# A change to a kernel

A Trainium2 kernel in raw Bass. Each change is traced through the code before it is run; then its result is given, and at the end why.

## The inputs

The reference program's inputs, by name, type and shape:

~~~text
L0_attn_x: float32 [1, 4096, 256]
L0_attn_ln1_g: float32 [256]
L0_attn_ln1_b: float32 [256]
L0_attn_Wqkv: float32 [256, 768]
L0_attn_bqkv: float32 [768]
L0_attn_Wo: float32 [256, 256]
L0_attn_bo: float32 [256]
L0_attn_ln2_g: float32 [256]
L0_attn_ln2_b: float32 [256]
L0_attn_W1: float32 [256, 1024]
L0_attn_b1: float32 [1024]
L0_attn_W2: float32 [1024, 256]
L0_attn_b2: float32 [256]
L0_ffn_rw: float32 [8, 256]
L0_ffn_rb: float32 [8]
L0_ffn_w1: float32 [8, 256, 1024]
L0_ffn_b1: float32 [8, 1024]
L0_ffn_w2: float32 [8, 1024, 256]
L0_ffn_b2: float32 [8, 256]
L0_ffn_sw1: float32 [256, 1024]
L0_ffn_sb1: float32 [1024]
L0_ffn_sw2: float32 [1024, 256]
L0_ffn_sb2: float32 [256]
~~~

## The kernel

This version passes the check below. Parts that the changes do not touch are left out, as marked.

~~~python
import numpy as np
import concourse.bass as bass
from concourse import mybir
from contextlib import ExitStack
F32, BF16, I32 = mybir.dt.float32, mybir.dt.bfloat16, mybir.dt.int32
F32R = mybir.dt.float32r
ACT, ALU, AX = mybir.ActivationFunctionType, mybir.AluOpType, mybir.AxisListType
P = 128
N, D = 4096, 256
H, HD = 16, 16
F, E = 1024, 8
NT = N // P
CH = 512
NC = N // CH
TPC = CH // P
EPS = 1e-5
def root_steps(nc, dve, made, out, var, root, t):
    sem, n = made
    steps = (lambda: nc.vector.reciprocal(out, root),
# ... lines 20 to 23 left out
    for step in steps:
# ... lines 25 to 28 left out
def product(nc, out, lhs, rhs, pick_l, pick_r, n, ready=None):
    terms = [(b, l, r) for b in range(n) for l, r in ((0, 0), (0, 1), (1, 0))]
    for at, (b, l, r) in enumerate(terms):
        if ready and (l, r) == (0, 0):
            ready(b)
        mm = nc.tensor.matmul(out, pick_l(lhs[l], b), pick_r(rhs[r], b), start=(at == 0), stop=(at == len(terms) - 1))
    return mm
def project_tokens(nc, io, scratch, keep):
    x, wqkv, rwT = io["x"], io["wqkv"], io["rwT"]
    with ExitStack() as ctx:
        sb = lambda name, shape, dt=F32: ctx.enter_context(nc.sbuf_tensor("proj_" + name, shape, dt))
        sem = lambda name: ctx.enter_context(nc.semaphore("proj_" + name))
        X = XN = keep["XN"]
        XNs = sb("XNs", [P, TPC, D])
        XNN = sb("XNN", [P, TPC, D])
        XT = sb("XT", [P, 2, CH])
# ... lines 45 to 47 left out
        RW = sb("RW", [P, 2, E])
# ... lines 49 to 55 left out
        QS = sb("QS", [P, 2, 2 * D])
        QR = sb("QR", [P, TPC, 2 * D])
# ... lines 58 to 68 left out
        WRAW = [flat(buf)[:, 0:3 * D] for buf in (QS, YS)]
# ... lines 70 to 85 left out
        ps = ctx.enter_context(nc.psum_tensor("psA", [P, 8, CH], F32))
        TB, QKB, VB, QTB = 0, 2, 4, 6
# ... lines 88 to 99 left out
        consts, first_part = sem("consts"), sem("first_part")
        x_in = [sem(f"x_in{c}") for c in range(NC // 2)]
        xv = x.rearrange("o (t p) d -> p (o t) d", p=P)
        with nc.Block() as block:
            @block.sync
            def _(sp):
                for c in range(NC):
                    sp.dma_start(X[:, TPC * c:TPC * (c + 1), :], xv[:, TPC * c:TPC * (c + 1), :]).then_inc(x_in[c // 2], 16)
                for dst, src in ((WRAW[0], wqkv[0:P, :]),
# ... lines 109 to 112 left out
                                 (BQ[:, :], io["bqkv"].rearrange("(a n) -> a n", a=1).broadcast_to([P, 3 * D])),
                                 (RB[:, :], io["rb"].rearrange("(a n) -> a n", a=1).broadcast_to([P, E])),
# ... lines 115 to 117 left out
                                 (SB2[:, :], io["sb2"].rearrange("(a n) -> a n", a=1).broadcast_to([P, D]))):
# ... lines 119 to 121 left out
                for buf, half in ((QB, 0), (QC, 1)):
                    sp.dma_start(buf[:, :, :].rearrange("p a b -> p (a b)").rearrange("p (f d) -> p f d", d=D),
                                 io["sw2"].rearrange("(h f p) d -> h p f d", p=P, h=2)[half, :, :, :]).then_inc(s2_in, 16)
                with sp.Fori(0, NC) as c:
# ... lines 126 to 138 left out
                sp.wait_ge(y_out, 16 * (NC + 1))
                for half in range(2):
                    sp.wait_ge(v_out[half], 16 * (NT // 2 + 1))
                for u in range(4):
                    sp.wait_ge(p_out[u], 16 * (NC + 1))
            @block.gpsimd
            def _(pool):
                nc.gpsimd.memset(ident[:, :], 0.0).then_inc(consts, 1)
                nc.gpsimd.memset(VA[:, :, :, :], 0.0).then_inc(consts, 1)
                pool.wait_ge(consts, 2)
                nc.gpsimd.affine_select(out=ident[:, :], in_=ident[:, :], compare_op=ALU.not_equal, fill=1.0,
                                        base=0, pattern=[[-1, P]], channel_multiplier=1).then_inc(va_ok, 1)
# ... lines 151 to 155 left out
                with pool.Fori(0, NC) as c:
                    for j in range(TPC):
                        pool.wait_ge(qk_biased, TPC * c + j + 1)
                        pool.wait_ge(rotated, TPC * c + j + 1)
                        nc.gpsimd.tensor_tensor(
                            QC[:, j % 2, :].rearrange("p (h d) -> p h d", d=HD),
                            QB[:, j % 2, :].rearrange("p (h d) -> p h d", d=HD),
                            COS[:, bass.ds(TPC * c + j, 1), :].broadcast_to([P, 2 * H, HD]), ALU.mult).then_inc(cosed, 1)
            @block.vector
            def _(dve):
# ... lines 166 to 172 left out
                for c in range(NC):
                    dve.wait_ge(x_in[c // 2], 32)
                    for t in range(TPC * c, TPC * (c + 1)):
                        nc.vector.bn_stats(ST[:, t, :], X[:, t, :]).then_inc(stats, 1)
# ... lines 177 to 183 left out
                for t in range(NT):
                    nc.vector.tensor_scalar(XN[:, t, :], X[:, t, :], MV[:, t, 0:1], R1[:, t:t + 1],
# ... lines 186 to 200 left out
                def rotate(c, j):
                    dve.wait_ge(cosed, TPC * c + j + 1)
                    dve.wait_ge(sined, 2 * (TPC * c + j + 1))
                    nc.vector.tensor_tensor(QR[:, j, :], QC[:, j % 2, :], QS[:, j % 2, :], ALU.add).then_inc(rotated, 1)
# ... lines 205 to 215 left out
                with dve.Fori(0, NC) as c:
                    for j in range(TPC):
# ... lines 218 to 232 left out
                        qs = QS[:, j % 2, :].rearrange("p (h d) -> p h d", d=HD)
                        for lo, hi in ((0, HD // 2), (HD // 2, 0)):
                            nc.vector.tensor_tensor(qs[:, :, lo:lo + HD // 2], qb[:, :, hi:hi + HD // 2],
                                                    SIN[:, bass.ds(TPC * c + j, 1), lo:lo + HD // 2].broadcast_to([P, 2 * H, HD // 2]),
# ... lines 237 to 255 left out
            def _(act):
# ... lines 257 to 286 left out
                with act.Fori(0, NC) as c:
                    stage_first((c + 1) % NC * TPC)
                    stage_second((c + 1) % NC * TPC)
# ... lines 290 to 300 left out
            def _(pe):
                def transposes(c, hidden):
                    for v, (src, need) in enumerate(((XNs, 1), (XNN, 5))):
                        pe.wait_ge(chunk_in, 5 * c + need)
                        for k in range(2):
                            if hidden is not None:
                                pe.wait_ge(h_act, hidden - 3 + 2 * v + k)
                            for j in range(TPC):
                                mm = nc.tensor.transpose(ps[:, TB + 2 * v + k, j * P:(j + 1) * P], src[:, j, k * P:(k + 1) * P], ident[:, :])
                            mm.then_inc(xposed, 1)
# ... lines 311 to 315 left out
                with pe.Fori(0, NC) as c:
                    pe.wait_ge(xt_ready, 4 * c + 4)
                    pe.wait_ge(nx_lo, 2 * (c + 1))
                    for j in range(TPC):
                        tok = slice(j * P, (j + 1) * P)
# ... lines 321 to 330 left out
                        for k in range(2):
                            mm = nc.tensor.matmul(ps[:, VB + j % 2, D:D + E], XT[:, k, tok], RW[:, k, :], start=(k == 0), stop=(k == 1))
                        mm.then_inc(v_ps, 1)
# ... lines 334 to 343 left out
                    for j in range(TPC):
                        pe.wait_ge(low_made, 4 * c + j + 1)
                        for i in range(TPC):
                            if j == 0:
                                pe.wait_ge(rotated, TPC * c + i + 3)
                            mm = nc.tensor.transpose(ps[:, QTB + j % 2, i * P:(i + 1) * P], QR[:, i, j * P:(j + 1) * P], ident[:, :])
                        mm.then_inc(qt_ps, 1)
# ... lines 351 to 357 left out
def routing(nc, ctx, scratch, keep, ps):
    CAP = N // E
    sb = lambda name, shape, dt=F32: ctx.enter_context(nc.sbuf_tensor("route_" + name, shape, dt))
    sem = lambda name: ctx.enter_context(nc.semaphore("route_" + name))
# ... lines 362 to 376 left out
    R = [sb(f"R{i}", [P, NT]) for i in range(2)]
# ... lines 378 to 384 left out
    consts, cum, link, ohb, slots, sent = sem("r_consts"), sem("r_cum"), sem("r_link"), sem("r_ohb"), sem("r_slots"), sem("r_sent")
    zeroed, zeroed_row = sem("r_zeroed"), sem("r_zeroed_row")
    over_t = lambda ap: ap.rearrange("p (a e) -> p a e", a=1).broadcast_to([P, NT, E])
    over_e = lambda ap: ap.rearrange("p (t a) -> p t a", a=1).broadcast_to([P, NT, E])
# ... lines 389 to 392 left out
    def constants(pool):
        nc.gpsimd.memset(tri[:, :], 1.0).then_inc(consts, 1)
        nc.gpsimd.memset(ones[:, :], 1.0).then_inc(consts, 1)
        nc.gpsimd.memset(ZR[:, :], 0.0).then_inc(zeroed_row, 1)
        pool.wait_ge(consts, 2)
        nc.gpsimd.affine_select(out=tri[:, :], in_=tri[:, :], compare_op=ALU.is_gt, fill=0.0, base=0,
                                pattern=[[1, P]], channel_multiplier=-1).then_inc(consts, 1)
        nc.gpsimd.iota(TOKI[:, :], pattern=[[P, NT]], base=0, channel_multiplier=1).then_inc(consts, 1)
# ... lines 401 to 405 left out
                                         in_=keep["XN"][:, t, :], in_offset=None).then_inc(sent, 16)
        pool.wait_ge(sent, 16 * NT)
    def count(pe):
        for i in range(2):
            pe.wait_ge(ohb, i + 1)
            pe.wait_ge(consts, 4)
            rhs = OHB[:, i, :, :].rearrange("p t e -> p (t e)")
            nc.tensor.matmul(ps[:, 2 * i, 0:NT * E], tri[:, :], rhs, start=True, stop=True).then_inc(cum, 1)
            nc.tensor.matmul(ps[:, 2 * i + 1, 0:NT * E], ones[:, :], rhs, start=True, stop=True).then_inc(cum, 1)
    def choose(dve):
        v = nc.vector
        made = [0]
        def link_up(ins):
            made[0] += 1
            ins.then_inc(link, 1)
            dve.wait_ge(link, made[0])
        def first_of(logits, i):
            link_up(v.tensor_reduce(M[:, :], logits[:, :, :], AX.X, ALU.max))
            link_up(v.tensor_tensor(A[:, :, :], logits[:, :, :], over_e(M[:, :]), ALU.is_equal))
            link_up(v.tensor_tensor(A[:, :, :], A[:, :, :], over_t(W8[:, :]), ALU.mult))
            link_up(v.tensor_reduce(R[i][:, :], A[:, :, :], AX.X, ALU.max))
            link_up(v.tensor_tensor(OH[i][:, :, :], A[:, :, :], over_e(R[i][:, :]), ALU.is_equal))
        def places(i, out):
            psv = lambda b: ps[:, b, 0:NT * E].rearrange("p (t e) -> p t e", e=E)
            dve.wait_ge(cum, 2 * (i + 1))
            link_up(v.tensor_copy(B[:, :, :], psv(2 * i + 1)))
            for e in range(E):
                link_up(v.tensor_tensor_scan(INC[:, :, e], ONE[:, :], B[:, :, e], 0.0, ALU.mult, ALU.add))
            link_up(v.tensor_tensor(B[:, :, :], INC[:, :, :], B[:, :, :], ALU.subtract))
            link_up(v.tensor_tensor(POS[:, :, :], psv(2 * i), B[:, :, :], ALU.add))
        for e in range(E):
            link_up(v.memset(W8[:, e:e + 1], float(E - e)))
        link_up(v.memset(ONE[:, :], 1.0))
        first_of(LG, 0)
        v.tensor_copy(OHB[:, 0, :, :], OH[0][:, :, :]).then_inc(ohb, 1)
        link_up(v.scalar_tensor_tensor(B[:, :, :], OH[0][:, :, :], BIG, LG[:, :, :], ALU.mult, ALU.add))
        first_of(B, 1)
        places(0, POS)
        link_up(v.tensor_tensor(A[:, :, :], OH[0][:, :, :], POS[:, :, :], ALU.mult))
        link_up(v.tensor_reduce(PT1[:, :], A[:, :, :], AX.X, ALU.add))
        link_up(v.tensor_scalar(KEPT[:, :], PT1[:, :], float(CAP), None, ALU.is_lt))
        link_up(v.tensor_scalar(USED[:, :], INC[:, NT - 1, :], float(CAP), None, ALU.min))
        link_up(v.tensor_scalar(OVF[:, :], KEPT[:, :], -1.0, 1.0, ALU.mult, ALU.add))
        v.tensor_tensor(OHB[:, 1, :, :], OH[1][:, :, :], over_e(OVF[:, :]), ALU.mult).then_inc(ohb, 1)
        places(1, POS)
        link_up(v.tensor_tensor(A[:, :, :], POS[:, :, :], over_t(USED[:, :]), ALU.add))
        link_up(v.tensor_tensor(A[:, :, :], A[:, :, :], OH[1][:, :, :], ALU.mult))
        link_up(v.tensor_reduce(PT2[:, :], A[:, :, :], AX.X, ALU.add))
        link_up(v.tensor_scalar(T2[:, :], PT2[:, :], float(CAP), None, ALU.is_lt))
        link_up(v.tensor_tensor(T2[:, :], T2[:, :], OVF[:, :], ALU.mult))
        link_up(v.tensor_tensor(FB[:, :], OVF[:, :], T2[:, :], ALU.subtract))
        for r, pos, gate, out in ((R[0], PT1, KEPT, S1), (R[1], PT2, T2, S2)):
            link_up(v.tensor_scalar(out[:, :], r[:, :], -float(CAP), float(N), ALU.mult, ALU.add))
            link_up(v.tensor_tensor(out[:, :], out[:, :], pos[:, :], ALU.add))
            link_up(v.tensor_tensor(out[:, :], out[:, :], gate[:, :], ALU.mult))
        dve.wait_ge(consts, 4)
        link_up(v.tensor_copy(TOK[:, :], TOKI[:, :]))
        link_up(v.tensor_scalar(TOK[:, :], TOK[:, :], float(N), None, ALU.add))
        link_up(v.tensor_tensor(TOK[:, :], TOK[:, :], FB[:, :], ALU.mult))
        link_up(v.tensor_tensor(S1[:, :], S1[:, :], S2[:, :], ALU.add))
        link_up(v.tensor_tensor(S1[:, :], S1[:, :], TOK[:, :], ALU.add))
        link_up(v.tensor_copy(SLOT[:, :], S1[:, :]))
        link_up(v.tensor_scalar(S1[:, :], S1[:, :], float(N - 1), None, ALU.min))
        link_up(v.tensor_copy(TAKE[:, :], S1[:, :]))
        link_up(v.tensor_scalar(KEPT[:, :], FB[:, :], -1.0, 1.0, ALU.mult, ALU.add))
        dve.sem_inc(slots, 1)
    return zero_places, constants, send_rows, count, choose, zeroed_row, ZR
HG = 4
NG = H // HG
TILE = P // 2
MROW, MROWS = 32, 4
TERMS = ((0, 0, 0), (HD, 0, 1), (MROW + MROWS, 1, 0))
KROWS = HD * len(TERMS) + MROWS
BIG = -1e30
def key_blocks(c):
    full = [(kb, 0) for kb in range(TPC * c + 1)]
    short = [(TPC * c + r, r) for r in reversed(range(1, TPC))]
    order = []
    for at, unit in enumerate(full):
        order.append(unit)
# ... lines 486 to 496 stand in the diff
        upto.append([])
        for k, (_, r) in enumerate(units[i]):
            room = min(room, 1.0) + PACE * (TPC - r) / TPC
            while at < end(i + 1 + AHEAD) and room >= cost[at]:
                room -= cost[at]
                at += 1
            if k >= len(units[i]) - 3:
                at = max(at, end(i + 2))
            if (i, k) == (LS - 1, len(units[i]) - 1):
                at = end(LS + AHEAD)
            upto[i].append(at)
    return upto
def attend(nc, io, scratch, keep):
    qk = scratch["qkp"].rearrange("s (w g b t d) n -> s w g t d b n", w=2, g=NG, b=2, t=2)
    vv = scratch["v"].rearrange("(t p) (g n) -> g p t n", p=P, g=NG)
    ao = scratch["ao"].rearrange("(g h d) n -> g h d n", g=NG, h=HG)
    den = scratch["den"].rearrange("(g h) n -> g h n", g=NG)
# ... lines 514 to 520 stand in the diff
    s_base = [1 + sum(2 * len(u) + 1 for u in units[:i]) for i in range(LS + 1)]
    u_base = [sum(len(u) for u in units[:i]) for i in range(LS + 1)]
    j_base = [sum(len(j) for j in jobs[:i]) for i in range(LS + 1)]
    ahead = [(m, n) for m in range(LS + AHEAD) for n in range(len(jobs[m % LS]))]
    upto = max_pass_pace(steps, units, jobs, j_base)
    RING = 3
    rows_at = lambda i: len(units[i]) - 2
    s_of = lambda i, k, pair: s_base[i] + 2 * k + pair + (1 if k > rows_at(i) else 0)
    s_rows = lambda i: s_base[i] + 2 * (rows_at(i) + 1)
    with ExitStack() as ctx:
        sb = lambda name, shape, dt=F32: ctx.enter_context(nc.sbuf_tensor("attn_" + name, shape, dt))
        sem = lambda name: ctx.enter_context(nc.semaphore("attn_" + name))
# ... lines 533 to 547 stand in the diff
        kv_in = [[sem(f"kv{w}_in{c}") for c in range(NC)] for w in range(2)]
        rows_set, early, consts, masks, ones_made, ones_in, stepped = sem("rows_set"), sem("early"), sem("consts"), sem("masks"), sem("ones_made"), sem("ones_in"), sem("stepped")
        scored, expd, pv_done, ou_ready = sem("scored"), sem("expd"), sem("pv_done"), sem("ou_ready")
        maxed, reduced, negmax, mparts = sem("maxed"), sem("reduced"), sem("negmax"), sem("mparts")
        ou_out = [sem("ou_out0"), sem("ou_out1")]
        zero_places, constants, send_rows, count, choose, zero_row, ZR = routing(nc, ctx, scratch, keep, ps)
        zeros_row = ZR[0:MROWS, :].rearrange("p (a n) -> p a n", a=1).broadcast_to([MROWS, 2 * CH // D, D])
        with nc.Block() as block:
            @block.sync
            def _(sp):
                def load_q(group, i):
                    c = steps[i % LS][1]
                    for t in range(2):
                        for r, a, _ in TERMS:
                            sp.dma_start(QS[TILE * t + r:TILE * t + r + HD, i % 4, :, :].bitcast(F32),
                                         qk[a, 0, bass.ds(group, 1), t, :, :, c * CH:(c + 1) * CH].rearrange("g d b n -> (g d) b n")).then_inc(q_in[i % 4], 16)
                        sp.dma_start(QS[TILE * t + MROW:TILE * t + MROW + MROWS, i % 4, :, :].bitcast(F32).rearrange("p b (x n) -> p (b x) n", n=D),
                                     zeros_row).then_inc(q_in[i % 4], 16)
                def load_k(w, group, c):
                    for t in range(2):
                        for r, _, a in TERMS:
                            sp.dma_start(KS[w][TILE * t + r:TILE * t + r + HD, :, c * CH:(c + 1) * CH].bitcast(F32),
                                         qk[a, 1, bass.ds(group, 1), t, :, :, c * CH:(c + 1) * CH].rearrange("g d b n -> (g d) b n")).then_inc(kv_in[w][c], 16)
                def load_v(w, group, c):
                    sp.dma_start(V[w][:, TPC * c:TPC * (c + 1), :],
                                 vv[bass.ds(group, 1), :, TPC * c:TPC * (c + 1), :].rearrange("g p t n -> (g p) t n")).then_inc(kv_in[w][c], 16)
                def store_sums(first, i):
                    w, c = steps[i]
                    for h in range(HG):
                        sp.dma_start(ao[bass.ds(first + w, 1), h, :, c * CH:(c + 1) * CH].rearrange("g r n -> (g r) n"),
                                     OU[32 * h:32 * h + HD, i % 2, :]).then_inc(ou_out[i % 2], 16)
                        sp.dma_start(den[bass.ds(first + w, 1), h:h + 1, c * CH:(c + 1) * CH].rearrange("g r n -> (g r) n"),
                                     OU[32 * h + HD:32 * h + HD + 1, i % 2, :]).then_inc(ou_out[i % 2], 16)
                sp.wait_ge(ones_made, 4)
# ... lines 582 to 589 stand in the diff
                        load_q(0, c)
                    load_k(0, 0, c)
                    load_v(0, 0, c)
                zero_places(sp)
                sp.dma_start(keep["W1"][:, :, :], io["w1"][0, :, :].rearrange("(k p) f -> p k f", p=P)).then_inc(early, 16)
                sp.dma_start(keep["W2"][:, :, :], io["w2"][0, :, :].rearrange("(f p) d -> p f d", p=P)).then_inc(early, 16)
                with sp.Fori(0, NG // 2) as g:
                    here = sp.snap(g * 2)
                    after = sp.snap((g + 1) % (NG // 2) * 2)
                    for i in range(LS):
                        sp.wait_ge(scored, g * S_PER + s_base[i])
                        sp.sem_inc(stepped, 1)
                        load_q(here + steps[i + 1 + AHEAD][0] if i + 1 + AHEAD < LS else after, i + 1 + AHEAD)
                        if i == 0:
                            sp.wait_ge(pv_done, g * U_PER + RING)
                            sp.sem_inc(stepped, 1)
                            for c in range(NC):
                                load_k(1, here + 1, c)
                                load_v(1, here + 1, c)
                        if i == NC + 1:
                            sp.wait_ge(pv_done, g * U_PER + RING + u_base[NC])
                            sp.sem_inc(stepped, 1)
                            for c in range(NC):
                                load_k(0, after, c)
                                load_v(0, after, c)
                        if i > 0:
                            sp.wait_ge(ou_ready, g * LS + i + 1)
                            sp.sem_inc(stepped, 1)
                            store_sums(here, i - 1)
                    sp.wait_ge(ou_ready, g * LS + LS + 1)
                    sp.sem_inc(stepped, 1)
                    store_sums(here, LS - 1)
                sp.wait_ge(early, 32)
                for half in range(2):
                    sp.wait_ge(ou_out[half], 32 * HG * (NG * NC // 2 + 1))
                for s in range(4):
                    sp.wait_ge(q_in[s], 128 * (LS // 4 * (NG // 2) + (1 if s <= AHEAD else 0)))
                for c in range(NC):
                    for w in range(2):
                        sp.wait_ge(kv_in[w][c], 112 * (NG // 2 + 1 - w))
            @block.gpsimd
            def _(pool):
                for b in range(2):
                    nc.gpsimd.memset(ONES[:, b, :], float(b)).then_inc(ones_made, 1)
                pool.wait_ge(ones_made, 2)
                for b in range(2):
# ... lines 636 to 671 stand in the diff
                        pe.wait_ge(expd, used)
                    for t in range(2):
                        for j in range(TPC):
                            mm = nc.tensor.matmul(ps[TILE * t + MROW:TILE * t + MROW + MROWS, 2 * (s % 2), j * P:(j + 1) * P],
                                                  MH[:, i % 4, j, t, :, :].rearrange("p b s -> p (b s)"), idb[:, :], start=True, stop=True)
                    mm.then_inc(scored, 1)
                def scores(g, i, k, pair):
                    w, c = steps[i]
                    kb, r = units[i][k]
                    s = s_of(i, k, pair)
                    if s > 1:
                        pe.wait_ge(expd, g * S_PER + s - 1)
                    if k == 0 and pair == 0:
                        pe.wait_ge(rows_set, g * LS + i + 1)
                        pe.wait_ge(expd, g * S_PER + (s_rows(i - 1) if i > 0 else 0) + 1)
                    for t in range(2):
                        rows = slice(TILE * t, TILE * t + KROWS)
# ... lines 689 to 696 stand in the diff
                    kb, r = units[i][k]
                    pe.wait_ge(expd, g * S_PER + s_of(i, k, 1) + 1)
                    if k == 0:
                        pe.wait_ge(ou_ready, g * LS + i + 1)
                    u = u_base[i] + k
                    for h in range(HG):
                        mm = nc.tensor.matmul(ps[32 * h:32 * (h + 1), PV, r * P:CH], V[w][:, kb, 32 * h:32 * (h + 1)],
                                              PB[:, u % RING, h, r * P:CH], start=(k == 0), stop=(k == len(units[i]) - 1))
                    mm.then_inc(pv_done, 1)
# ... lines 706 to 716 stand in the diff
                    at = j_base[AHEAD]
                    for i in range(LS):
                        def ask(count):
# ... lines 720 to 726 stand in the diff
                            scores(g, i, k, 0)
                            ask(at + new // 4)
                            scores(g, i, k, 1)
                            ask(upto[i][k] - new // 2)
                            if k == rows_at(i):
                                max_rows(i + 1, s_rows(i), g * S_PER + s_rows(i) - 1, g * LS + i + 2)
                            if behind is not None:
                                weigh(g, *behind)
                            behind = (i, k)
                            ask(upto[i][k])
                    weigh(g, *behind)
            @block.scalar
            def _(act):
                def rows(i, s, need):
                    act.wait_ge(scored, need)
                    for t in range(2):
                        rows = slice(TILE * t + MROW, TILE * t + MROW + MROWS)
                        nc.scalar.activation(QS[rows, i % 4, :, :], ps[rows, 2 * (s % 2):2 * (s % 2) + 1, :].broadcast_to([MROWS, 2, CH]),
                                             ACT.Copy).then_inc((rows_set, expd)[t], 1)
                def sums(g, i):
                    act.wait_ge(pv_done, RING + g * U_PER + u_base[i + 1])
                    act.wait_ge(ou_out[i % 2], 32 * HG * (g * (LS // 2) + i // 2 + 1))
                    nc.scalar.activation(OU[:, i % 2, :], ps[:, PV, :], ACT.Copy).then_inc(ou_ready, 1)
                act.sem_inc(ou_out[0], 32 * HG)
                act.sem_inc(ou_out[1], 32 * HG)
                act.wait_ge(q_in[0], 128)
                rows(0, 0, 1)
                with act.Fori(0, NG // 2) as g:
                    for i in range(LS):
                        for k in range(len(units[i])):
                            kb, r = units[i][k]
                            u = u_base[i] + k
                            for pair in range(2):
                                s = s_of(i, k, pair)
                                act.wait_ge(scored, g * S_PER + s + 1)
                                if pair == 0:
                                    act.wait_ge(pv_done, g * U_PER + u + 1)
                                nc.scalar.activation(PB[:, u % RING, 2 * pair:2 * pair + 2, r * P:CH],
                                                     ps[:, 2 * (s % 2):2 * (s % 2) + 2, r * P:CH], ACT.Exp, scale=HD ** -0.5).then_inc(expd, 1)
                            if k == rows_at(i):
                                rows(i + 1, s_rows(i), g * S_PER + s_rows(i) + 1)
                            if k == 0 and i > 0:
                                sums(g, i - 1)
                    sums(g, LS - 1)
# ... lines 771 to 780 stand in the diff
                        dve.wait_ge(mparts, before)
                    slot = m % 4
                    nc.vector.tensor_reduce(NM[:, slot, :], MX[:, slot, :, 0:steps[m % LS][1] + 1], AX.X, ALU.max, negate=True).then_inc(negmax, 1)
                    dve.wait_ge(negmax, 2 * before + 1)
                    nm = NM[:, slot, :].rearrange("p (j b t) -> p j t b", b=2, t=2)
                    nc.vector.tensor_copy(MH[:, slot, :, :, :, 0], nm).then_inc(negmax, 1)
                    dve.wait_ge(negmax, 2 * before + 2)
                    nc.vector.tensor_tensor(MH[:, slot, :, :, :, 1], nm, MH[:, slot, :, :, :, 0], ALU.subtract).then_inc(mparts, 1)
                choose(dve)
                for m in range(AHEAD):
                    for n, job in enumerate(jobs[m], j_base[m]):
                        reduce_job(m, n, n + 1, job)
                    finish(m, j_base[m + 1], m)
                with dve.Fori(0, NG // 2) as g:
                    for m in range(AHEAD, LS + AHEAD):
                        first = j_base[m] if m < LS else J_PER + j_base[m - LS]
                        dve.wait_ge(negmax, 2 * (g * LS + m))
                        for off, job in enumerate(jobs[m % LS], first):
                            reduce_job(m, off, g * J_PER + off + 1, job)
                        finish(m, g * J_PER + first + len(jobs[m % LS]), g * LS + m)
def networks(nc, io, scratch, keep, kind):
    experts, dense = kind == "experts", kind == "dense"
    FBK = F // P
    KX = D // P
    QW = 4
    with ExitStack() as ctx:
        sb = lambda name, shape, dt=F32: ctx.enter_context(nc.sbuf_tensor(f"{name}_{kind}", shape, dt))
        sem = lambda name: ctx.enter_context(nc.semaphore(f"{kind}_{name}"))
        EB = E if experts else 1
        XI = sb("XI", [P, TPC, D])
        XF = sb("XF", [P, KX, CH])
        XH, XL = sb("XH", [P, KX, CH], F32R), sb("XL", [P, KX, CH], F32R)
        W1, W2, W1H, W1L, W2H, W2L = [keep[name] for name in ("W1", "W2", "W1H", "W1L", "W2H", "W2L")]
        B1 = sb("B1", [P, EB, FBK])
        B2 = sb("B2", [P, EB, D])
        HT = sb("HT", [P, FBK, CH])
        HH, HL = sb("HH", [P, FBK, CH], F32R), sb("HL", [P, FBK, CH], F32R)
        Y = sb("Y", [P, TPC, D])
        X1, MV, ident = keep["XN"], keep["MV"], keep["ident"]
        ps = ctx.enter_context(nc.psum_tensor(f"ps_{kind}", [P, 8, CH], F32))
        TB, YB, OB = 0, 4, (6, 7, 2, 3)
        b_in, x_in, w2_hi, w2_lo = sem("b_in"), sem("x_in"), sem("w2_hi"), sem("w2_lo")
        xposed, x_sb, x_hi, x_lo = sem("xposed"), sem("x_sb"), sem("x_hi"), sem("x_lo")
        h_ps, h_act, h_hi, h_lo = sem("h_ps"), sem("h_act"), sem("h_hi"), sem("h_lo")
        y_ps, y_taken, y_done, y_out = sem("y_ps"), sem("y_taken"), sem("y_done"), sem("y_out")
        stepped = sem("stepped")
        if experts:
            w1_in, w1_hi, w1_lo, w2_in = sem("w1_in"), sem("w1_hi"), sem("w1_lo"), sem("w2_in")
            AO, DN, AT = sb("AO", [P, 2, CH]), sb("DN", [P, 2, CH]), sb("AT", [P, 2, CH])
            RC = sb("RC", [P, CH])
            WO, BO = sb("WO", [P, 2, D]), sb("BO", [P, D])
            ST = sb("ST", [P, NT, 6])
            wo_in, den_in, inv, inv_out, ao_in = sem("wo_in"), sem("den_in"), sem("inv"), sem("inv_out"), sem("ao_in")
            at_ready, o_ps, o_sum, x1_ready, st_ready, mv_ready = sem("at"), sem("o_ps"), sem("o_sum"), sem("x1"), sem("st"), sem("mv")
        if dense:
            G2 = sb("G2", [P, 2, KX])
            SD, VE, RD, TN = [sb(n, [P, NT]) for n in ("SD", "VE", "RD", "TN")]
            XR = sb("XR", [P, TPC, D])
            YS, YG = sb("YS", [P, TPC, D]), sb("YG", [P, TPC, D])
            G = sb("G", [P, TPC, D])
            TI = sb("TI", [P, TPC], I32)
            xi_ready, y_sum = sem("xi"), sem("y_sum")
            index, indexed, root, product_made, ys_in, yg_in, kept, mixed, gated = sem("index"), sem("indexed"), sem("root"), sem("product"), sem("ys_in"), sem("yg_in"), sem("kept"), sem("mixed"), sem("gated")
        nb = 2 if experts else 4
        row = lambda ap, n: ap.rearrange("(a n) -> a n", a=1).broadcast_to([P, n])
        tile = lambda buf, i, j: buf[:, bass.ds(TPC * i + j, 1), :].rearrange("p a d -> p (a d)")
        quarter = lambda w, q: w[:, :, :].rearrange("p a b -> p (a b)")[:, q * KX * F // QW:(q + 1) * KX * F // QW]
        with nc.Block() as block:
            @block.sync
            def _(sp):
                def load_x(i):
                    sp.dma_start(XI[:, :, :], scratch["xs"][bass.ds(i * CH, CH), :].rearrange("(j p) d -> p j d", p=P)).then_inc(x_in, 16)
                def load_sums(i):
                    sp.dma_start(AO[:, :, :], scratch["ao"].rearrange("(k p) n -> p k n", p=P)[:, :, bass.ds(i * CH, CH)]).then_inc(ao_in, 16)
                    for h in range(H):
                        r = h % (H // 2) * HD
                        sp.dma_start(DN[r:r + HD, h // (H // 2), :], scratch["inv"][h:h + 1, bass.ds(i * CH, CH)].broadcast_to([HD, CH])).then_inc(ao_in, 16)
                sp.sem_inc(y_ps, TPC)
                sp.sem_inc(y_done, TPC)
                if experts:
# ... lines 861 to 879 left out
                with sp.Fori(0, NC) as i:
                    after = sp.snap((i + 1) % NC)
# ... lines 882 to 908 left out
                sp.wait_ge(y_out, 16 * (NC + 1))
                if experts:
                    sp.wait_ge(x_in, 16 * (NC + 1))
                    sp.wait_ge(ao_in, 16 * (H + 1) * (NC + 1))
                    sp.wait_ge(w1_in, 16 * (NC + 1))
                    sp.wait_ge(w2_in, 16 * (NC + 1))
            @block.gpsimd
            def _(pool):
# ... lines 917 to 925 left out
                with pool.Fori(0, NC) as i:
# ... lines 927 to 948 left out
            def _(pe):
                def transposes():
                    for k in range(KX):
                        for j in range(TPC):
                            mm = nc.tensor.transpose(ps[:, TB + k, j * P:(j + 1) * P], XI[:, j, k * P:(k + 1) * P], ident[:, :])
                        mm.then_inc(xposed, 1)
                pe.wait_ge(*((x_in, 16) if experts else (xi_ready, TPC)))
                transposes()
                with pe.Fori(0, NC) as i:
# ... lines 958 to 967 left out
                    if experts:
                        pe.wait_ge(at_ready, 2 * (i + 2))
                        for j in range(TPC):
# ... lines 971 to 975 left out
                            for k in range(2):
                                mm = nc.tensor.matmul(ps[:, OB[j], 0:D], AT[:, k, j * P:(j + 1) * P], WO[:, k, :], start=(k == 0), stop=(k == 1))
                            mm.then_inc(o_ps, 1)
# ... lines 979 to 985 left out
            def _(act):
# ... lines 987 to 1009 left out
                with act.Fori(0, NC) as i:
# ... lines 1011 to 1028 left out
            def _(dve):
# ... lines 1030 to 1056 left out
                with dve.Fori(0, NC) as i:
# ... lines 1058 to 1062 left out
                    if dense:
                        dve.wait_ge(xposed, KX * (i + 1))
                        center((i + 1) % NC)
                    cut(HT, HH, HL, FBK, FBK * i, h_act, h_hi, h_lo)
                    if dense:
                        dve.wait_ge(ys_in, 16 * (i + 1))
                        dve.wait_ge(yg_in, 16 * TPC * (i + 1))
                        for j in range(TPC):
                            at = bass.ds(TPC * i + j, 1)
                            nc.vector.tensor_scalar(YG[:, j, :], YG[:, j, :], keep["KEPT"][:, at], None, ALU.mult).then_inc(kept, 1)
                        for j in range(TPC):
                            at = bass.ds(TPC * i + j, 1)
                            dve.wait_ge(kept, TPC * i + j + 1)
                            nc.vector.scalar_tensor_tensor(YS[:, j, :], YS[:, j, :], keep["FB"][:, at], YG[:, j, :], ALU.mult, ALU.add).then_inc(mixed, 1)
# ... lines 1077 to 1116 left out
        sb = lambda name, shape, dt=F32: ctx.enter_context(nc.sbuf_tensor(name, shape, dt))
# ... lines 1118 to 1156 left out
~~~

## The check

Each version is built for the chip and then run in the instruction-level simulator with its race detector on. The run must end, and the outputs must be finite and agree with the reference within bounds. A version can fail by a data race, a semaphore race, a deadlock, NaN or inf, wrong values, a read of memory that it has not written, or a refusal by the build. The simulator fills memory that was never written with NaN and refuses most reads of bytes that still belong to an earlier tile.

## Change 1, to the kernel above

~~~diff
--- before.py
+++ after.py
@@ -486,11 +486,14 @@
         if at < len(short) and c > 0:
             order.append(short[at])
     return order if c > 0 else full + short
+def diagonal_jobs(c):
+    wide = [(j, (t, t + 2), c) for j in range(TPC // 2) for t in range(2)]
+    return wide + [(j, (h,), c) for j in range(TPC // 2, TPC) for h in range(HG)]
 AHEAD = 2
 PACE = 4.5
 def max_pass_pace(steps, units, jobs, j_base):
     LS = len(steps)
-    cost = [(TPC if kc < steps[m % LS][1] else j + 1) / TPC for m in range(LS + AHEAD) for j, _, kc in jobs[m % LS]]
+    cost = [len(hs) * (TPC if kc < steps[m % LS][1] else j + 1) / TPC for m in range(LS + AHEAD) for j, hs, kc in jobs[m % LS]]
     end = lambda m: j_base[m] if m <= LS else j_base[LS] + j_base[m - LS]
     at, room, upto = end(AHEAD), 0.0, []
     for i in range(LS):
@@ -514,7 +517,7 @@
     steps = [(0, c) for c in range(NC)] + [(1, c) for c in reversed(range(NC))]
     LS = len(steps)
     units = [key_blocks(c) for _, c in steps]
-    jobs = [[(j, h, kc) for kc in range(c + 1) for j in range(TPC) for h in range(HG)] for _, c in steps]
+    jobs = [[(j, (h,), kc) for kc in range(c) for j in range(TPC) for h in range(HG)] + diagonal_jobs(c) for _, c in steps]
     S_PER = sum(2 * len(u) + 1 for u in units)
     J_PER = sum(len(j) for j in jobs)
     U_PER = sum(len(u) for u in units)
@@ -533,15 +536,16 @@
         KS = [sb(f"KS{w}", [P, 2, N], F32R) for w in range(2)]
         V = [sb(f"V{w}", [P, NT, HG * 2 * HD]) for w in range(2)]
         QS = sb("QS", [P, 4, 2, CH], F32R)
-        ONES = sb("ONES", [MROWS, 2, CH])
+        ONES = sb("ONES", [MROWS, 2, P])
         PB = sb("PB", [P, RING, HG, CH])
         MX = sb("MX", [P, 4, TPC * HG, NC])
         NM = sb("NM", [P, 4, TPC * HG])
         MH = sb("MH", [P, 4, TPC, 2, 2, 2], BF16)
         OU = sb("OU", [P, 2, CH])
         idb = sb("idb", [P, P], BF16)
-        mask_qk = sb("mask_qk", [P, P], BF16)
-        mask_kq = sb("mask_kq", [P, P], BF16)
+        later_qk = [sb(f"later_qk{half}", [P, P], BF16) for half in range(2)]
+        later_kq = [sb(f"later_kq{half}", [P, P], BF16) for half in range(2)]
+        hide = sb("hide", [P, 2, TILE], BF16)
         ps = ctx.enter_context(nc.psum_tensor("psB", [P, 8, CH], F32))
         PV, MB = 4, 5
         q_in = [sem(f"q_in{s}") for s in range(4)]
@@ -582,8 +586,8 @@
                 for w in range(2):
                     for t in range(2):
                         for b in range(2):
-                            sp.dma_start(KS[w][TILE * t + MROW:TILE * t + MROW + MROWS, b, :].bitcast(F32).rearrange("p (x n) -> p x n", n=CH),
-                                         ONES[:, b:b + 1, :].broadcast_to([MROWS, NC, CH])).then_inc(ones_in, 16)
+                            sp.dma_start(KS[w][TILE * t + MROW:TILE * t + MROW + MROWS, b, :].bitcast(F32).rearrange("p (x n) -> p x n", n=P),
+                                         ONES[:, b:b + 1, :].broadcast_to([MROWS, NT, P])).then_inc(ones_in, 16)
                 sp.wait_ge(zero_row, 1)
                 for c in range(NC):
                     if c <= AHEAD:
@@ -636,36 +640,65 @@
                     nc.gpsimd.memset(ONES[0:2, b, :], float(1 - b)).then_inc(ones_made, 1)
                 constants(pool)
                 nc.gpsimd.memset(idb[:, :], 0.0).then_inc(consts, 1)
-                nc.gpsimd.memset(mask_qk[:, :], 0.0).then_inc(consts, 1)
-                nc.gpsimd.memset(mask_kq[:, :], 0.0).then_inc(consts, 1)
-                pool.wait_ge(consts, 3)
+                nc.gpsimd.memset(hide[:, :, :], 0.0).then_inc(masks, 1)
+                for half in range(2):
+                    nc.gpsimd.memset(later_qk[half][:, :], 1.0).then_inc(masks, 1)
+                    nc.gpsimd.memset(later_kq[half][:, :], 1.0).then_inc(masks, 1)
+                pool.wait_ge(consts, 1)
+                pool.wait_ge(masks, 5)
                 nc.gpsimd.affine_select(out=idb[:, :], in_=idb[:, :], compare_op=ALU.not_equal, fill=1.0, base=0,
                                         pattern=[[-1, P]], channel_multiplier=1).then_inc(masks, 1)
-                nc.gpsimd.affine_select(out=mask_qk[:, :], in_=mask_qk[:, :], compare_op=ALU.is_ge, fill=BIG, base=0,
-                                        pattern=[[-1, P]], channel_multiplier=1).then_inc(masks, 1)
-                nc.gpsimd.affine_select(out=mask_kq[:, :], in_=mask_kq[:, :], compare_op=ALU.is_ge, fill=BIG, base=0,
-                                        pattern=[[1, P]], channel_multiplier=-1).then_inc(masks, 1)
-                pool.wait_ge(masks, 3)
+                for t in range(2):
+                    pool.wait_ge(masks, 6 + 5 * t)
+                    rows = slice(TILE * t, TILE * (t + 1))
+                    nc.gpsimd.affine_select(out=hide[rows, :, :], in_=hide[rows, :, :], compare_op=ALU.not_equal, fill=BIG, base=0,
+                                            pattern=[[0, 2], [-1, TILE]], channel_multiplier=1).then_inc(masks, 1)
+                    for half in range(2):
+                        nc.gpsimd.affine_select(out=later_qk[half][rows, :], in_=later_qk[half][rows, :], compare_op=ALU.is_gt, fill=0.0,
+                                                base=TILE * half, pattern=[[-1, P]], channel_multiplier=1).then_inc(masks, 1)
+                        nc.gpsimd.affine_select(out=later_kq[half][rows, :], in_=later_kq[half][rows, :], compare_op=ALU.is_gt, fill=0.0,
+                                                base=-TILE * half, pattern=[[1, P]], channel_multiplier=-1).then_inc(masks, 1)
+                pool.wait_ge(masks, 16)
                 send_rows(pool)
             @block.tensor
             def _(pe):
                 def max_job(reads, i, off, job, used, q_need):
-                    j, h, kc = job
+                    j, hs, kc = job
                     w, c = steps[i % LS]
                     width = CH if kc < c else P * (j + 1)
-                    if h == 0 and j == 0 and kc == 0:
+                    if hs[0] == 0 and j == 0 and kc == 0:
                         pe.wait_ge(q_in[i % 4], q_need)
-                    if h == 0 and j == 0:
+                    if hs[0] == 0 and j == 0:
                         pe.wait_ge(kv_in[w][kc], 112 * (reads + 1))
                     if used is not None:
                         pe.wait_ge(reduced, used)
                     bank = MB + off % 3
-                    rows, b = slice(TILE * (h % 2), TILE * (h % 2) + KROWS), h // 2
-                    mm = nc.tensor.matmul(ps[:, bank, 0:width], QS[rows, i % 4, b, j * P:(j + 1) * P],
-                                          KS[w][rows, b, kc * CH:kc * CH + width], start=True, stop=(kc < c))
-                    if kc == c:
-                        mm = nc.tensor.matmul(ps[:, bank, width - P:width], idb[:, :], mask_qk[:, :], start=False, stop=True)
-                    mm.then_inc(maxed, 1)
+                    for at, h in enumerate(hs):
+                        rows, b = slice(TILE * (h % 2), TILE * (h % 2) + KROWS), h // 2
+                        mm = nc.tensor.matmul(ps[:, bank, at * width:(at + 1) * width], QS[rows, i % 4, b, j * P:(j + 1) * P],
+                                              KS[w][rows, b, kc * CH:kc * CH + width], start=(at == 0), stop=(kc < c))
+                    return mm
+                def hide_later_keys(off, job, half):
+                    j, hs, _ = job
+                    t, n, width = hs[0] % 2, len(hs), P * (j + 1)
+                    first = width - P + TILE * half
+                    out = ps[:, MB + off % 3, 0:n * width].rearrange("p (h n) -> p h n", h=n)[:, :, first:first + TILE]
+                    rows = slice(TILE * t, TILE * (t + 1))
+                    return nc.tensor.matmul(out, later_qk[half][rows, :], hide[rows, 0:n, :], start=False, stop=(half == 1))
+                def max_jobs(reads, i, off, at, used, q_need):
+                    if at % 2 == 1 and jobs[i % LS][at][2] == steps[i % LS][1]:
+                        return
+                    if jobs[i % LS][at][2] < steps[i % LS][1]:
+                        max_job(reads, i, off, jobs[i % LS][at], used(0), q_need).then_inc(maxed, 1)
+                        return
+                    both = jobs[i % LS][at:at + 2]
+                    for n, job in enumerate(both):
+                        max_job(reads, i, off + n, job, used(n), q_need)
+                    for half in range(2):
+                        for n, job in enumerate(both):
+                            mm = hide_later_keys(off + n, job, half)
+                            if half == 1:
+                                mm.then_inc(maxed, 1)
                 def max_rows(i, s, used, need):
                     pe.wait_ge(mparts, need)
                     if used is not None:
@@ -689,8 +722,11 @@
                         mm = nc.tensor.matmul(ps[:, 2 * (s % 2) + t, r * P:CH], KS[w][rows, pair, kb * P:(kb + 1) * P],
                                               QS[rows, i % 4, pair, r * P:CH], start=True, stop=(kb < TPC * c))
                     if kb >= TPC * c:
-                        for t in range(2):
-                            mm = nc.tensor.matmul(ps[:, 2 * (s % 2) + t, r * P:(r + 1) * P], idb[:, :], mask_kq[:, :], start=False, stop=True)
+                        for half in range(2):
+                            for t in range(2):
+                                rows = slice(TILE * t, TILE * (t + 1))
+                                mm = nc.tensor.matmul(ps[:, 2 * (s % 2) + t, r * P + TILE * half:r * P + TILE * (half + 1)],
+                                                      later_kq[half][rows, :], hide[rows, 0, :], start=False, stop=(half == 1))
                     mm.then_inc(scored, 1)
                 def weigh(g, i, k):
                     w = steps[i][0]
@@ -706,11 +742,12 @@
                 pe.sem_inc(ou_ready, 1)
                 pe.sem_inc(pv_done, RING)
                 count(pe)
-                pe.wait_ge(masks, 3)
+                pe.wait_ge(masks, 16)
                 pe.wait_ge(ones_in, 16 * 8)
                 for m in range(AHEAD):
-                    for n, job in enumerate(jobs[m], j_base[m]):
-                        max_job(0, m, n, job, n - 2 if n > 2 else None, 128)
+                    for at in range(len(jobs[m])):
+                        off = j_base[m] + at
+                        max_jobs(0, m, off, at, lambda n: off + n - 2 if off + n > 2 else None, 128)
                 max_rows(0, 0, None, 1)
                 with pe.Fori(0, NG // 2) as g:
                     behind = None
@@ -720,7 +757,7 @@
                             nonlocal at
                             while at < count:
                                 m, n = ahead[at]
-                                max_job(g + m // LS, m, at, jobs[m % LS][n], g * J_PER + at - 2, 128 * (LS // 4 * g + m // 4 + 1))
+                                max_jobs(g + m // LS, m, at, n, lambda more: g * J_PER + at + more - 2, 128 * (LS // 4 * g + m // 4 + 1))
                                 at += 1
                         for k in range(len(units[i])):
                             new = upto[i][k] - at
@@ -771,10 +808,12 @@
             @block.vector
             def _(dve):
                 def reduce_job(m, off, need, job):
-                    j, h, kc = job
-                    w = CH if kc < steps[m % LS][1] else P * (j + 1)
+                    j, hs, kc = job
+                    n, w = len(hs), CH if kc < steps[m % LS][1] else P * (j + 1)
+                    first = HG * j + hs[0]
                     dve.wait_ge(maxed, need)
-                    nc.vector.tensor_reduce(MX[:, m % 4, HG * j + h, kc:kc + 1], ps[:, MB + off % 3, 0:w], AX.X, ALU.max).then_inc(reduced, 1)
+                    nc.vector.tensor_reduce(MX[:, m % 4, first:first + 2 * n - 1:2, kc], ps[:, MB + off % 3, 0:n * w].rearrange("p (h n) -> p h n", h=n),
+                                            AX.X, ALU.max).then_inc(reduced, 1)
                 def finish(m, all_jobs, before):
                     dve.wait_ge(reduced, all_jobs)
                     if not isinstance(before, int) or before > 0:
~~~

### Trace

1. Hunks in order.
- `diagonal_jobs(c)` is new: jobs carry head tuples `hs`, wide for j = 0, 1. `cost` is scaled by `len(hs)`.
- `jobs` changes, and with it `J_PER` and `j_base`.
- `ONES` shrinks to [4,2,128]. The masks become `later_qk`, `later_kq` (two each) and `hide`. The KS ones loads use P-wide pieces.
- Pool: new memsets and affine_selects, with `masks` reaching 16.
- PE: `max_job` takes several heads; `hide_later_keys` and `max_jobs` are new; banks are 5 + off % 3, with waits on `reduced`.
- `scores`: the mask is added by four K=64 matmuls.
- PE start: waits `masks` 16. The prologue and `ask` call `max_jobs`.
- DVE: `reduce_job` reduces one or two heads into strided MX columns.

2. Pool counts. `masks` gets 1 + 4 = 5 from memsets, then 6 from idb. The t=0 round adds 5 (11) and the t=1 round adds 5 (16). The waits are 5, 6, 11 and 16, each covering everything issued before it. The local `consts` gets only the idb memset, and the wait is 1. PE's wait of 16 covers every mask. This closes.

3. ONES. The source [4, NT=32, P=128] holds 4096 per row, equal to the KS row of N. All of ONES is written by `memset(ONES[:, b, :])` and then `ONES[0:2]`, and SP waits `ones_made` 4. Closed.

4. Mask algebra. `later_qk[half]` keeps 1 where 64·half + p − q > 0, so key 64·half+p is later than query q. `hide` has BIG where p = n. The product puts BIG at column first+n, with first = width − 128 + 64·half. For j=1, head offset 0: width 256, first 128 then 192, inside each head's 256 columns. `later_kq[half]` keeps 1 where key − p − 64·half > 0, with output queries 64·half + p. Both are right, and all products are finite. Row slices start at 0 or 64.

5. Could two row tiles write one bank? A wide job has heads (t, t+2), both at rows 64t, and `t = hs[0] % 2` puts the hiding matmul on the same rows. In `scores`, bank 2*(s%2)+t uses rows 64t for both product and mask. There, different banks serve different row tiles.

6. Written bits. Job (1,(0,2),c): head 0 starts with start=True over columns 0:256, clearing the whole bank. Head 2 writes 256:512 with start=False on clear bits, so it overwrites. As the Trainium skill's PSUM page states, a clear bit means overwrite and a set bit means add. The hiding matmuls add onto set bits. Width 2·256 = 512 columns is exactly one bank. The output AP [128,2,64] matches moving `hide[rows, 0:2, :]`, 128 elements.

7. Does DVE fill every MX entry? `first:first + 2*n - 1:2` gives HG·j+h for h = t and t+2 when n=2, and one column when n=1. Diagonal jobs: 4 wide, 8 single, covering j 0..3 × h 0..3. The input view [P,n,w] reduces to [P,n]. Nothing is missing.

8. Pair issue. Step c has 16c + 12 jobs, an even number, so pairs align and an odd diagonal index returns early. The second of a pair waits for `reduced` off − 1, meaning job off−2 and earlier, whose `maxed` increments are already issued. `maxed` rises twice at the pair's end, in job order. If `ask` stops after the even one, the odd one has been issued already. There is no cycle.

9. Bank rotation inside one Fori trip. Job off uses bank 5 + off%3. The previous user is off−3, and the wait `reduced >= off-2` says jobs 0..off−3 are reduced. Prologue: 12 + 28 = 40 jobs; the loop starts at `at = j_base[AHEAD]` = 40, bank 5+1 = 6. Previous user is 37, with wait 38. Good for g = 0. Middle trip, at = 500: bank 5+2, previous user 497, wait 498.

10. Does the rotation survive the trip boundary, where `at` returns to 40 while the semaphore uses g·J_PER + at? Previously J_PER = 2·16·(1+…+8) = 1152 = 3·384, so bank by local index equalled bank by global index. Now J_PER = 2·(16·28 + 12·8) = 2·544 = 1088 = 3·362 + 2. This is not a multiple of 3.

11. Last jobs of g=0: at = 1125, 1126, 1127 (J_PER + 40 = 1128 is the end), on banks 5, 6, 7. First jobs of g=1: at = 40, bank 6, global 1128. Its wait is `g * J_PER + at + more - 2` = 1126, which says jobs 0..1125 are reduced. Bank 6 was last written by job 1126, whose reduction brings `reduced` to 1127. It is not covered. Next, at = 41, bank 7, wait 1127; its last user, job 1127, needs 1128. Not covered either. at = 42, bank 5, wait 1128: covered.

12. Could another wait order PE behind those two reductions? Jobs 1126 and 1127 belong to m = 17. `max_rows(i + 1, ...)` at i = 15 waits `mparts` for m = 16 only. The wait covering m = 17 is in `max_rows(1)` of g = 1, at k = `rows_at(0)` = 2. But `upto[0][0]` has room 4.5·4/4 = 4.5 at k = 0, and m=2 jobs with kc<2 cost 1, so new jobs are asked at k = 0. The `scores` waits are on `expd` and `rows_set`. `weigh` waits on `expd` and `ou_ready`. Those come from ScalarE, which never waits on `reduced` or on m=17's `negmax`. `q_in` for m=2 follows SP's waits on `scored`, `pv_done` and `ou_ready`, and `kv_in` is likewise not behind DVE's m=17 work. The Fori supplies no printed join of PE and DVE.

13. DVE uses the same local index: `first` = J_PER + j_base[m − LS] for m=17 and j_base[2] = 40 for g = 1. Banks agree with PE, so DVE reads bank 6 for job 1126 while PE may write it for job 40. The reader also has to finish its pending bank 6 read after a two-job `maxed` burst, so the gap is narrow but real. NG//2 = 2, so the boundary occurs.

14. Other places. QS slot m%4 is in steps and the KS reload thresholds are in units, not jobs, so J_PER does not shift them. The cost list only paces issue. MX slots also go by step. Nothing earlier surfaces at build from the printed lines.

15. Weighing. Masks, accumulation flags and reductions hold. The certain defect is J_PER losing divisibility by 3: at the start of the second Fori trip TensorE may overwrite banks 6 and 7 without being ordered after VectorE's reads of jobs 1126 and 1127. The race detector should report this PSUM hazard before any value comparison. The forecast is a data race.

Verdict before the run: it fails with a data race (chance of passing: 6 in 100).

### Result

The version failed with a data race.

~~~text
PsumBankConflict: PSUM bank conflict (core 0): PE WRITE(psB) and the earlier DVE READ(psB) both use PSUM bank 6, partitions 0-31, and nothing orders them: the earlier instruction is DVE instruction #1873 and engine PE is only synchronized with DVE instructions through #1872.
Prior Instruction I-21561 : DVE TensorReduce wait:S[attn_maxed]>=R[DVE_tmp_21558] out=[dt.float32@attn_MX_set+241:[[512, 128], [16, 1]]] in=[dt.float32@psB_set+3072:[[4096, 128], [512, 1], [1, 512]]] op=AluOpType.max axis=AxisListType.X  update:S[attn_reduced]++1
Current Instruction I-3374 :  PE Matmult wait:S[attn_reduced]>=R[PE_tmp_3371] out=[dt.float32@psB_set+3072:[[4096, 128], [1, 512]]] in=[dt.float32r@attn_KS0_set:[[8192, 52], [1, 512]], dt.float32r@attn_QS_set+2048:[[4096, 52], [1, 128]]] start_tensor_calc=True stop_tensor_calc=True tile_size=(64, 128) tile_position=(0, 0)  update:S[attn_maxed]++1
~~~

## Trying a fix

Step 11 found this fault. The message's bank 6, written by I-3374, is local job 40 of the second trip; DVE #1873 is the reduction of job 1126, while the wait for 1126 covers only DVE work through #1872, job 1125's reduction.

~~~diff
--- before.py
+++ after.py
@@ -758,5 +758,5 @@
                             while at < count:
                                 m, n = ahead[at]
-                                max_jobs(g + m // LS, m, at, n, lambda more: g * J_PER + at + more - 2, 128 * (LS // 4 * g + m // 4 + 1))
+                                max_jobs(g + m // LS, m, at, n, lambda more: g * J_PER + at + more - (1 if at < j_base[AHEAD] + 2 else 2), 128 * (LS // 4 * g + m // 4 + 1))
                                 at += 1
                         for k in range(len(units[i])):
~~~

Jobs 40 and 41 of trip 1 now wait for 1127 and 1128 reductions, covering banks 6 and 7; job 42 already waits for 1128. Every awaited job has been issued and its `maxed` increment attached, so no cycle appears, also in trip 0. `U_PER` = 288 and `S_PER` = 592 keep their rings aligned. Values and a hidden later fault remain the risk, since the run stopped early in trip 1. Chance of passing: 90 in 100.

The patched version passed the check.

The pass confirms that raising these two waits removes the reported conflict and exposes no second fault; the patched version was not run on a chip. It cures the fault and keeps the whole change. In trip 0 jobs 40 and 41 each wait for one reduction more than bank reuse needs. The 1 fits a remainder of 2: with remainder 1, job 40 would need a wait without subtraction, so a job count with that remainder means mending this line again.

## Why change 1 failed

The rule comes from the code: a bank chosen by a trip-local index and a wait counted across trips that leaves out the last two jobs agree only if `J_PER` is a multiple of 3. The old total kept them aligned without any line that required it. A chip would be exposed too: the Trainium skill's PSUM page says that a TensorE write overlapping a VectorE read in one bank and quadrant raises `PSUM_COLLISION` and mostly returns wrong data. Whether they overlap there is not known.

The trace in hindsight. Steps 10 and 11 decided it, and their counts hold. Step 12 left the trip boundary resting on there being no printed join of PE and DVE; the message settles that for job 1126. The conflict of job 41 in bank 7 was never reported, because the run stopped at job 40. The patched version raises both waits, and no run tested either alone.

To carry over. When a change alters how many jobs a loop trip issues, recount the per-trip total modulo the number of rotating PSUM banks. If the bank comes from a trip-local index and the wait from a global count, compare the last jobs of one trip with the first of the next.
